# A change to a kernel

A Trainium2 kernel in raw Bass. Each change is traced through the code before it is run; then its result is given, and at the end why.

## The inputs

The reference program's inputs, by name, type and shape:

~~~text
dense_ctx: float32 [2048, 16]
ids: int32 [2048, 32]
tbl_0: float32 [12500, 16]
tbl_1: float32 [1000, 16]
tbl_2: float32 [1250, 16]
tbl_3: float32 [1000, 16]
tbl_4: float32 [1000, 16]
tbl_5: float32 [12500, 16]
tbl_6: float32 [1250, 16]
tbl_7: float32 [125000, 16]
tbl_8: float32 [125000, 16]
tbl_9: float32 [12500, 16]
tbl_10: float32 [12500, 16]
tbl_11: float32 [1000, 16]
tbl_12: float32 [1250, 16]
tbl_13: float32 [125000, 16]
tbl_14: float32 [1250, 16]
tbl_15: float32 [125000, 16]
tbl_16: float32 [1250, 16]
tbl_17: float32 [125000, 16]
tbl_18: float32 [1000, 16]
tbl_19: float32 [1250, 16]
tbl_20: float32 [1250, 16]
tbl_21: float32 [1250, 16]
tbl_22: float32 [1250, 16]
tbl_23: float32 [1000, 16]
tbl_24: float32 [1000, 16]
tbl_25: float32 [1250, 16]
tbl_26: float32 [12500, 16]
tbl_27: float32 [125000, 16]
tbl_28: float32 [12500, 16]
tbl_29: float32 [125000, 16]
tbl_30: float32 [125000, 16]
tbl_31: float32 [125000, 16]
W_top1: float32 [512, 512]
b_top1: float32 [512]
W_top2: float32 [512, 256]
b_top2: float32 [256]
W_top3: float32 [256, 1]
~~~

## The kernel

This version passes the check below.

~~~python
from contextlib import ExitStack
import concourse.bass as bass
from concourse import mybir
P = 128
B, F, D = 2048, 32, 16
N_DENSE, H1, H2 = 16, 512, 256
N_PAIRS = F * (F - 1) // 2
TILES = B // P
CHUNKS = (N_PAIRS + N_DENSE) // P
LAST = N_PAIRS - (CHUNKS - 1) * P
F32 = mybir.dt.float32
BF16 = mybir.dt.bfloat16
F16 = mybir.dt.float16
I32 = mybir.dt.int32
ALU = mybir.AluOpType
ACT = mybir.ActivationFunctionType
AX = mybir.AxisListType
VOCABS = [12500, 1000, 1250, 1000, 1000, 12500, 1250, 125000, 125000, 12500, 12500, 1000, 1250, 125000, 1250, 125000,
          1250, 125000, 1000, 1250, 1250, 1250, 1250, 1000, 1000, 1250, 12500, 125000, 12500, 125000, 125000, 125000]
SMALL = [f for f in range(F) if VOCABS[f] == 1250] + [f for f in range(F) if VOCABS[f] == 1000]
LARGE = [f for f in range(F) if f not in SMALL]
FIELDS = SMALL + LARGE
S = len(SMALL)
TENS = sum(VOCABS[f] == 1250 for f in SMALL)
EIGHTS = S - TENS
ROWS = 125
CANDS = [VOCABS[f] // ROWS for f in SMALL]
CAND_AT = [sum(CANDS[:i]) for i in range(S + 1)]
N_CANDS = CAND_AT[S]
SLOTS = max(CANDS)
FAR = -2.0 ** 126
ROUNDS = [(0, 3), (3, 3), (6, 2), (8, 2), (10, 4), (14, 3)]
PARTS = 3
SUB = 16
EVEN = ROWS // 16 * 16
STRETCHES = [(0, 9), (9, 8)]
TURNED = 4
GROUPS = [7, 5, 3]
GROUP_AT = [S + sum(GROUPS[:g]) for g in range(len(GROUPS) + 1)]
SHIFTS = (S - 1) // 2
CIRCLES = [(GROUPS[0] - 1) // 2, (GROUPS[1] - 1) // 2, 0]
SMALL_PLACE = SHIFTS
PLACES = [SHIFTS + GROUP_AT[g] + sum(CIRCLES[:g + 1]) for g in range(len(GROUPS))]
N_PLACES = SHIFTS + F + sum(CIRCLES)
PAIR_AT = [0, S * SHIFTS]
for g_, n_ in enumerate(GROUPS):
    PAIR_AT.append(PAIR_AT[-1] + n_ * GROUP_AT[g_])
    PAIR_AT.append(PAIR_AT[-1] + n_ * (n_ - 1) // 2)
TURN_SUMS = 3
SUM_AT = TURN_SUMS * P
N_SUMS = N_PAIRS - SUM_AT
LAST_PIECES = [(1, 0, 3), (1, 3, 2), (2, 0, 1), (2, 1, 1), (2, 2, 1)]
def mlp_input_rows():
    rows = []
    def pair(i, j):
        a, b = sorted((FIELDS[i], FIELDS[j]))
        rows.append(a * (2 * F - a - 1) // 2 + b - a - 1)
    for k in range(SHIFTS, 0, -1):
        for i in range(S):
            pair(i, (i - k) % S)
    for a, n, circle in zip(GROUP_AT, GROUPS, CIRCLES):
        for j in range(a, a + n):
            for i in range(a):
                pair(j, i)
        if circle:
            for k in range(circle, 0, -1):
                for i in range(n):
                    pair(a + i, a + (i - k) % n)
        else:
            for k in range(1, n):
                for i in range(n - k):
                    pair(a + i, a + i + k)
    assert sorted(rows) == list(range(N_PAIRS))
    return rows + list(range(N_PAIRS, N_PAIRS + N_DENSE))
def runs_of(fields):
    runs = []
    for pos, f in enumerate(fields):
        if runs and runs[-1][1] + runs[-1][2] == f:
            runs[-1][2] += 1
        else:
            runs.append([pos, f, 1])
    return runs
def dlrm_tower(nc, dense, ids, small_ids, ids_dram, tables, w1, b1, w2, b2, w3, out):
    with ExitStack() as ctx:
        def sb(name, shape, dt=F32):
            return ctx.enter_context(nc.sbuf_tensor(name, shape, dt))
        def sem(name):
            return ctx.enter_context(nc.semaphore(name))
        emb = sb("emb", [P, TILES, N_PLACES * D])
        idx = sb("idx", [P, TILES, F], I32)
        tab = sb("tab", [ROWS, N_CANDS * D])
        parts = sb("parts", [ROWS, PARTS, N_CANDS * D], BF16)
        ids_flat = sb("ids_flat", [P, S, SUB], I32)
        groups_int = sb("groups_int", [P, S, SUB], I32)
        groups_f16 = sb("groups_f16", [P, S, SUB], F16)
        gids = sb("gids", [P, 2, S * P], F16)
        distance = sb("distance", [ROWS, S * P], BF16)
        onehot = sb("onehot", [ROWS, 2, S, P], BF16)
        row_int = sb("row_int", [P, 1], I32)
        row = sb("row", [P, 1])
        minus_row = sb("minus_row", [P, 1])
        row_ten_int = sb("row_ten_int", [P, 1], I32)
        row_ten = sb("row_ten", [P, 1])
        one = sb("one", [P, 1])
        scrap = sb("scrap", [P, 1])
        cand_int = sb("cand_int", [P, SLOTS], I32)
        field_int = sb("field_int", [P, TENS, SLOTS], I32)
        place_int = sb("place_int", [P, TENS * SLOTS], I32)
        same_field = sb("same_field", [P, TENS * SLOTS])
        same_place = sb("same_place", [P, TENS * SLOTS])
        others = sb("others", [P, TENS * SLOTS], BF16)
        far_ten = sb("far_ten", [P, TENS * D * SLOTS], BF16)
        far_eight = sb("far_eight", [P, EIGHTS * D * CANDS[TENS]], BF16)
        tenth = sb("tenth", [P, TILES, F], I32)
        of_ten = sb("of_ten", [P, TILES, F])
        of_eight = sb("of_eight", [P, TILES, F], I32)
        mask = sb("mask", [P, TILES, S * SLOTS], BF16)
        named_ten = sb("named_ten", [P, B], BF16)
        named_eight = sb("named_eight", [P, B], BF16)
        prod = sb("prod", [P, N_PAIRS * D])
        z_last = sb("z_last", [P, 2, (CHUNKS - TURN_SUMS) * P])
        zT = sb("zT", [P, 2, CHUNKS, P])
        h1T = sb("h1T", [P, H1 // P, P])
        h2T = sb("h2T", [P, H2 // P, P])
        y = sb("y", [1, B])
        w1_sb = sb("w1_sb", [P, CHUNKS, H1])
        w2_sb = sb("w2_sb", [P, H1 // P, H2])
        w3_sb = sb("w3_sb", [P, H2 // P])
        b1_sb = sb("b1_sb", [P, H1 // P])
        b2_sb = sb("b2_sb", [P, H2 // P])
        ident = sb("ident", [P, P])
        ident_bf = sb("ident_bf", [P, P], BF16)
        bank = ctx.enter_context(nc.psum_tensor("bank", [P, 8, 512], F32))
        Z_BANK, E_BANK, H1_BANK, H2_BANK, LOOK_BANK = 0, 2, 3, 5, 6
        Y_COL = 2 * P
        END_H1_BANK, END_H2_BANK = (3, 4, 6, 7), (5, 0)
        CAND_BANK, CAND_COL = 3, 400
        WAKE_BANK, WAKES = 5, 12
        TURN_BANK = [(6, 7), (3, 4), (5, 3), (4, 5)]
        first_ids_loaded = sem("first_ids_loaded")
        ids_loaded = sem("ids_loaded")
        flat_loaded = sem("flat_loaded")
        w_loaded = sem("w_loaded")
        dense_loaded = [sem(f"dense_loaded{i}") for i in range(2)]
        ident_zeroed = sem("ident_zeroed")
        ident_ready = sem("ident_ready")
        ident_bf_ready = sem("ident_bf_ready")
        iotas_made = sem("iotas_made")
        ones_made = sem("ones_made")
        consts_made = sem("consts_made")
        row_steps = sem("row_steps")
        others_steps = sem("others_steps")
        groups_steps = sem("groups_steps")
        groups_stored = sem("groups_stored")
        gids_loaded = [sem(f"gids_loaded{i}") for i in range(2)]
        cand_steps = sem("cand_steps")
        masks_made = sem("masks_made")
        awake = sem("awake")
        mask_turned = sem("mask_turned")
        named_made = sem("named_made")
        tab_loaded = [sem(f"tab_loaded{i}") for i in range(len(ROUNDS))]
        tab_copied = sem("tab_copied")
        first_rest = sem("first_rest")
        second_part = sem("second_part")
        parts_made = sem("parts_made")
        first_onehot = sem("first_onehot")
        distance_made = sem("distance_made")
        onehot_made = sem("onehot_made")
        looked = sem("looked")
        picked = sem("picked")
        wrapped = sem("wrapped")
        landed = [[sem(f"landed{g}_{i}") for i in range(2)] for g in range(len(GROUPS))]
        last_landed = [sem(f"last_landed{i}") for i in range(len(LAST_PIECES))]
        e_copied = sem("e_copied")
        made = sem("made")
        last_made = sem("last_made")
        summed = sem("summed")
        z_summed = sem("z_summed")
        z_copied = sem("z_copied")
        h1_ready = sem("h1_ready")
        h1_done = sem("h1_done")
        h1_end = sem("h1_end")
        h2_ready = sem("h2_ready")
        h2_done = sem("h2_done")
        h2_end = sem("h2_end")
        y_ready = sem("y_ready")
        y_copied = sem("y_copied")
        stored = sem("stored")
        dense_v = dense.rearrange("(t p) m -> p t m", p=P)
        scratch = ids_dram[0:1, :, :].rearrange("k f b -> (k f b)")
        def cols_of(r):
            first, n = ROUNDS[r]
            return slice(CAND_AT[first] * D, CAND_AT[first + n] * D)
        def width_of(r):
            first, n = ROUNDS[r]
            return (CAND_AT[first + n] - CAND_AT[first]) * D
        def emb_at(t, place, n):
            return emb[:, bass.ds(t, 1), place * D:(place + n) * D]
        def strided(a, dims):
            return bass.AP(tensor=a.tensor, offset=a.offset, ap=[a.ap[0]] + dims)
        SMALL_STEP, GROUP0_STEP, CIRCLE0_STEP, GROUP1_STEP, CIRCLE1_STEP, BANK_STEP, LAST_STEP = range(7)
        GROUP_STEPS = [GROUP0_STEP, GROUP1_STEP, BANK_STEP]
        STEPS = 7
        COPIES = 3
        LAST_TILE = TILES - 1
        def steps_done(t, step):
            return STEPS * t + step + 1
        def copies_done(t, copy):
            return COPIES * t + copy + 1
        def chunks_done(t, c):
            return CHUNKS * t + c + 1
        SUMS = 2
        def sums_done(t, k):
            return SUMS * t + k + 1
        def rounds_done(t, r):
            return len(ROUNDS) * t + r + 1
        def stretches_done(t, k):
            return len(STRETCHES) * (t - 1) + k + 1
        block = ctx.enter_context(nc.Block())
        def load_tables(eng, r, skip=0, count=None):
            first, n = ROUNDS[r]
            for i in range(first + skip, first + (count or n)):
                rows = tables[SMALL[i]].rearrange("(p x) d -> p (x d)", x=CANDS[i])
                at = slice(CAND_AT[i] * D, CAND_AT[i + 1] * D)
                eng.dma_start(tab[0:EVEN, at], rows[0:EVEN, :]).then_inc(tab_loaded[r], 16)
                eng.dma_start(tab[EVEN:ROWS, at], rows[EVEN:ROWS, :]).then_inc(tab_loaded[r], 16)
        @block.sync
        def _(sp):
            sp.dma_start(ids_flat[:], small_ids.rearrange("f (p n) -> p f n", n=SUB)).then_inc(flat_loaded, 16)
            load_tables(sp, 0)
            def load_gids(t):
                sp.dma_start(gids[:, t % 2, :], scratch[t * S * P:(t + 1) * S * P].rearrange("(o x) -> o x", o=1)
                             .to_broadcast([P, S * P])).then_inc(gids_loaded[t % 2], 16)
            def load_dense(t):
                sp.dma_start(z_last[:, t % 2, N_SUMS:N_SUMS + N_DENSE], dense_v[:, t, :]
                             ).then_inc(dense_loaded[t % 2], 16)
            sp.wait_ge(groups_steps, 4)
            sp.dma_start(scratch.rearrange("(p x) -> p x", p=P), groups_f16[:].rearrange("p f n -> p (f n)")
                         ).then_inc(groups_stored, 16)
            load_tables(sp, 2)
            load_tables(sp, 4, 0, 2)
            sp.wait_ge(groups_stored, 16)
            load_gids(0)
            load_tables(sp, 4, 2)
            load_tables(sp, 5)
            load_gids(1)
            load_dense(0)
            load_dense(1)
            sp.dma_start(w1_sb[:], w1.rearrange("(c p) n -> p c n", p=P)).then_inc(w_loaded, 16)
            sp.dma_start(w2_sb[:], w2.rearrange("(c p) n -> p c n", p=P)).then_inc(w_loaded, 16)
            sp.dma_start(w3_sb[:], w3).then_inc(w_loaded, 16)
            sp.dma_start(b1_sb[:], b1).then_inc(w_loaded, 16)
            sp.dma_start(b2_sb[:], b2).then_inc(w_loaded, 16)
            sp.wait_ge(first_onehot, 1)
            load_gids(2)
            for t in range(2, TILES):
                if t + 1 < TILES:
                    sp.wait_ge(distance_made, stretches_done(t - 1, len(STRETCHES) - 1))
                    load_gids(t + 1)
                sp.wait_ge(summed, chunks_done(t - 2, CHUNKS - 1))
                load_dense(t)
            out_row = out.rearrange("b o -> o b")
            sp.wait_ge(y_copied, TILES)
            sp.dma_start(out_row[:, 0:LAST_TILE * P], y[:, 0:LAST_TILE * P]).then_inc(stored, 16)
            sp.wait_ge(y_copied, TILES + 1)
            sp.dma_start(out_row[:, LAST_TILE * P:B], y[:, LAST_TILE * P:B]).then_inc(stored, 16)
            sp.wait_ge(stored, 32)
        @block.gpsimd
        def _(pool):
            nc.gpsimd.iota(row_int[:], pattern=[[1, 1]], base=0, channel_multiplier=1).then_inc(iotas_made, 1)
            nc.gpsimd.iota(cand_int[:], pattern=[[1, SLOTS]], base=0, channel_multiplier=0).then_inc(iotas_made, 1)
            nc.gpsimd.iota(field_int[:], pattern=[[1, TENS], [0, SLOTS]], base=0, channel_multiplier=0
                           ).then_inc(iotas_made, 1)
            nc.gpsimd.iota(place_int[:], pattern=[[1, TENS * SLOTS]], base=0, channel_multiplier=0
                           ).then_inc(iotas_made, 1)
            nc.gpsimd.memset(ident[:], 0.0).then_inc(ident_zeroed, 1)
            pool.wait_ge(ident_zeroed, 1)
            nc.gpsimd.affine_select(out=ident[:], in_=ident[:], compare_op=ALU.not_equal, fill=1.0, base=0,
                                    pattern=[[-1, P]], channel_multiplier=1).then_inc(ident_ready, 1)
            pool.wait_ge(first_ids_loaded, 16)
            for t in range(TILES):
                if t == 1:
                    pool.wait_ge(ids_loaded, 16)
                for g, n in enumerate(GROUPS):
                    if t >= 2:
                        pool.wait_ge(made, steps_done(t - 2, GROUP_STEPS[g]))
                    for i in range(n):
                        f = FIELDS[GROUP_AT[g] + i]
                        at = (PLACES[g] + i) * D
                        done = landed[g][t % 2]
                        if t == LAST_TILE:
                            for k, (group, first, count) in enumerate(LAST_PIECES):
                                if group == g and first <= i < first + count:
                                    done = last_landed[k]
                        nc.gpsimd.indirect_dma_start(
                            emb[:, t, at:at + D], None, tables[f],
                            bass.IndirectOffsetOnAxis(ap=idx[:, t, f:f + 1], axis=0)
                        ).then_inc(done, 16)
        @block.vector
        def _(dve):
            nc.vector.memset(one[:], 1.0).then_inc(ones_made, 1)
            nc.vector.memset(y[:, 0:1], 0.0).then_inc(y_copied, 1)
            nc.vector.memset(y[:, 1:2], 0.0).then_inc(h1_done, 2)
            dve.wait_ge(iotas_made, 4)
            nc.vector.tensor_copy(row[:], row_int[:]).then_inc(row_steps, 1)
            nc.vector.tensor_scalar(minus_row[:], row_int[:], -1.0, None, ALU.mult).then_inc(consts_made, 1)
            nc.vector.tensor_copy(bank[:, CAND_BANK, CAND_COL:CAND_COL + SLOTS], cand_int[:]).then_inc(consts_made, 1)
            nc.vector.tensor_scalar(row_ten_int[:], row_int[:], 6554, None, ALU.mult).then_inc(row_steps, 1)
            dve.wait_ge(row_steps, 2)
            nc.vector.tensor_scalar(row_ten_int[:], row_ten_int[:], 16, None, ALU.logical_shift_right
                                    ).then_inc(row_steps, 1)
            dve.wait_ge(row_steps, 3)
            nc.vector.tensor_copy(row_ten[:], row_ten_int[:]).then_inc(row_steps, 1)
            dve.wait_ge(row_steps, 4)
            nc.vector.tensor_scalar(same_field[:], field_int[:].rearrange("p f c -> p (f c)"), row_ten[:], FAR,
                                    ALU.is_equal, ALU.mult).then_inc(others_steps, 1)
            nc.vector.tensor_scalar(same_place[:], place_int[:], row[:], -FAR, ALU.is_equal, ALU.mult
                                    ).then_inc(others_steps, 1)
            dve.wait_ge(others_steps, 2)
            nc.vector.tensor_tensor(others[:], same_field[:], same_place[:], ALU.add).then_inc(others_steps, 1)
            dve.wait_ge(others_steps, 3)
            for far, fields, n in ((far_ten, TENS, SLOTS), (far_eight, EIGHTS, CANDS[TENS])):
                nc.vector.tensor_copy(far[:].rearrange("p (f d c) -> p f d c", d=D, c=n),
                                      strided(others[:], [[SLOTS, fields], [0, D], [1, n]])).then_inc(others_steps, 1)
            dve.wait_ge(ident_ready, 1)
            nc.vector.tensor_copy(ident_bf[:], ident[:]).then_inc(ident_bf_ready, 1)
            dve.wait_ge(flat_loaded, 16)
            nc.vector.tensor_scalar(groups_int[:, 0:TENS, :], ids_flat[:, 0:TENS, :], 6554, None, ALU.mult
                                    ).then_inc(groups_steps, 1)
            nc.vector.tensor_scalar(groups_int[:, TENS:S, :], ids_flat[:, TENS:S, :], 3, None,
                                    ALU.logical_shift_right).then_inc(groups_steps, 1)
            dve.wait_ge(groups_steps, 2)
            nc.vector.tensor_scalar(groups_int[:, 0:TENS, :], groups_int[:, 0:TENS, :], 16, None,
                                    ALU.logical_shift_right).then_inc(groups_steps, 1)
            dve.wait_ge(groups_steps, 3)
            nc.vector.tensor_copy(groups_f16[:], groups_int[:]).then_inc(groups_steps, 1)
            def candidates(first, end, steps):
                tiles = slice(first, end)
                nc.vector.tensor_scalar(tenth[:, tiles, :], idx[:, tiles, :], 6554, None, ALU.mult
                                        ).then_inc(cand_steps, 1)
                nc.vector.tensor_scalar(of_eight[:, tiles, :], idx[:, tiles, :], 7, None, ALU.bitwise_and)
                dve.wait_ge(cand_steps, steps + 1)
                nc.vector.tensor_scalar(tenth[:, tiles, :], tenth[:, tiles, :], 16, None, ALU.logical_shift_right
                                        ).then_inc(cand_steps, 1)
                dve.wait_ge(cand_steps, steps + 2)
                nc.vector.scalar_tensor_tensor(out=of_ten[:, tiles, :], in0=tenth[:, tiles, :], scalar=-10.0,
                                               in1=idx[:, tiles, :], op0=ALU.mult, op1=ALU.add
                                               ).then_inc(cand_steps, 1)
                dve.wait_ge(cand_steps, steps + 3)
                for at0, fields, cand in ((0, SMALL[0:TENS], of_ten), (TENS, SMALL[TENS:S], of_eight)):
                    for pos, f, count in runs_of(fields):
                        at = (at0 + pos) * SLOTS
                        c = cand[:, tiles, f:f + count]
                        number = bank[:, CAND_BANK, CAND_COL:CAND_COL + SLOTS]
                        nc.vector.tensor_tensor(
                            mask[:, tiles, at:at + count * SLOTS].rearrange("p t (f c) -> p t f c", c=SLOTS),
                            strided(c, [c.ap[1], c.ap[2], [0, SLOTS]]),
                            strided(number, [[0, end - first], [0, count], [1, SLOTS]]), ALU.is_equal
                        ).then_inc(masks_made, 1)
            dve.wait_ge(first_ids_loaded, 16)
            dve.wait_ge(ids_loaded, 16)
            dve.wait_ge(consts_made, 2)
            candidates(0, TURNED, 0)
            def rest_after_first(r):
                dve.wait_ge(tab_copied, 2 * r + 2)
                left = bank[0:ROWS, r, 0:width_of(r)]
                nc.vector.tensor_tensor(left, left, parts[:, 0, cols_of(r)], ALU.subtract).then_inc(first_rest, 1)
            def third_part(r):
                dve.wait_ge(second_part, r + 1)
                nc.vector.tensor_tensor(parts[:, 2, cols_of(r)], bank[0:ROWS, r, 0:width_of(r)],
                                        parts[:, 1, cols_of(r)], ALU.subtract).then_inc(parts_made, 1)
            def onehot_of_first():
                dve.wait_ge(gids_loaded[0], 16)
                nc.vector.tensor_scalar(onehot[:, 0, :, :].rearrange("p f (j n) -> p f j n", n=SUB),
                                        gids[0:ROWS, 0, :].rearrange("p (j f n) -> p f j n", f=S, n=SUB),
                                        row[0:ROWS, :], None, ALU.is_equal).then_inc(first_onehot, 1)
            def pick(t, r, look_bank=None):
                dve.wait_ge(looked, rounds_done(t, r))
                first, n = ROUNDS[r]
                from_bank = LOOK_BANK + r % 2 if look_bank is None else look_bank
                nc.vector.tensor_reduce(
                    emb_at(t, SMALL_PLACE + first, n).rearrange("p a x -> p (a x)"),
                    bank[:, from_bank, 0:width_of(r)].rearrange("p (x c) -> p x c", c=CANDS[first]),
                    AX.X, ALU.max).then_inc(picked, 1)
            def small_products(t, after=True):
                dve.wait_ge(e_copied, copies_done(t, 0))
                dve.wait_ge(wrapped, t + 1)
                if after:
                    dve.wait_ge(summed, chunks_done(t - 1, 1))
                nc.vector.tensor_tensor(
                    prod[:, 0:PAIR_AT[1] * D].rearrange("p (k x) -> p k x", k=SHIFTS),
                    strided(bank[:, E_BANK, 0:S * D], [[0, SHIFTS], [1, S * D]]),
                    strided(emb_at(t, 0, SHIFTS + S), [[D, SHIFTS], [1, S * D]]), ALU.mult).then_inc(made, 1)
            def group_with_before(t, g, first, n):
                a = GROUP_AT[g]
                at = PAIR_AT[1 + 2 * g] + first * a
                return nc.vector.tensor_tensor(
                    prod[:, at * D:(at + n * a) * D].rearrange("p (j i d) -> p j i d", j=n, d=D),
                    strided(emb_at(t, PLACES[g] + first, n), [[D, n], [0, a], [1, D]]),
                    strided(bank[:, E_BANK, 0:a * D], [[0, n], [D, a], [1, D]]), ALU.mult)
            def circle(t, g):
                a, n, k = GROUP_AT[g], GROUPS[g], CIRCLES[g]
                at = PAIR_AT[2 + 2 * g]
                return nc.vector.tensor_tensor(
                    prod[:, at * D:(at + k * n) * D].rearrange("p (k x) -> p k x", k=k),
                    strided(bank[:, E_BANK, a * D:(a + n) * D], [[0, k], [1, n * D]]),
                    strided(emb_at(t, PLACES[g] - k, k + n), [[D, k], [1, n * D]]), ALU.mult)
            def last_group_inside(t):
                g = len(GROUPS) - 1
                at = PAIR_AT[2 + 2 * g]
                for k in range(1, GROUPS[g]):
                    n = GROUPS[g] - k
                    last = nc.vector.tensor_tensor(
                        prod[:, at * D:(at + n) * D],
                        strided(emb_at(t, PLACES[g], n), [[1, n * D]]),
                        strided(emb_at(t, PLACES[g] + k, n), [[1, n * D]]), ALU.mult)
                    at += n
                return last
            def sum_pairs(t, place, first, end):
                nc.vector.tensor_reduce(z_last[:, place, first - SUM_AT:end - SUM_AT],
                                        prod[:, first * D:end * D].rearrange("p (a d) -> p a d", d=D),
                                        AX.X, ALU.add).then_inc(z_summed, 1)
            def window(t, place, lands, before=1, look=True, last=False):
                small_products(t, before > 0)
                if before == 0:
                    candidates(TURNED, TILES, 3)
                if look:
                    pick(t + 1, 0)
                    pick(t + 1, 1)
                dve.wait_ge(landed[0][place], lands * 16 * GROUPS[0])
                group_with_before(t, 0, 0, GROUPS[0]).then_inc(made, 1)
                if look:
                    pick(t + 1, 2)
                    pick(t + 1, 3)
                dve.wait_ge(e_copied, copies_done(t, 1))
                if before > 0:
                    dve.wait_ge(summed, chunks_done(t - 1, TURN_SUMS - 1))
                    dve.wait_ge(z_summed, sums_done(t - 1, 1))
                circle(t, 0).then_inc(made, 1)
                if last:
                    return
                dve.wait_ge(landed[1][place], lands * 16 * GROUPS[1])
                group_with_before(t, 1, 0, GROUPS[1]).then_inc(made, 1)
                if look:
                    pick(t + 1, 4)
                    pick(t + 1, 5)
                dve.wait_ge(e_copied, copies_done(t, 2))
                circle(t, 1).then_inc(made, 1)
                dve.wait_ge(made, steps_done(t, CIRCLE1_STEP))
                if before > 1:
                    dve.wait_ge(summed, chunks_done(t - 2, CHUNKS - 1))
                sum_pairs(t, place, SUM_AT, PAIR_AT[5])
                dve.wait_ge(landed[2][place], lands * 16 * GROUPS[2])
                group_with_before(t, 2, 0, GROUPS[2]).then_inc(made, 1)
                last_group_inside(t).then_inc(made, 1)
                dve.wait_ge(made, steps_done(t, LAST_STEP))
                sum_pairs(t, place, PAIR_AT[5], N_PAIRS)
            def last_fields(t, place):
                def piece(k):
                    g, first, n = LAST_PIECES[k]
                    dve.wait_ge(last_landed[k], 16 * n)
                    return group_with_before(t, g, first, n)
                row2 = GROUP_AT[2]
                dve.wait_ge(summed, chunks_done(t - 2, CHUNKS - 1))
                piece(0)
                piece(1).then_inc(made, 1)
                dve.wait_ge(e_copied, copies_done(t, 2))
                circle(t, 1)
                piece(2).then_inc(last_made, 1)
                dve.wait_ge(last_made, 1)
                sum_pairs(t, place, SUM_AT, PAIR_AT[5] + row2)
                piece(3)
                piece(4)
                last_group_inside(t).then_inc(last_made, 1)
                dve.wait_ge(last_made, 2)
                sum_pairs(t, place, PAIR_AT[5] + row2, N_PAIRS)
            rest_after_first(0)
            for r in range(len(ROUNDS)):
                if r + 1 < len(ROUNDS):
                    rest_after_first(r + 1)
                third_part(r)
                if r == 2:
                    onehot_of_first()
                if r > 2:
                    pick(0, r - 3, look_bank=r - 3)
            for r in range(len(ROUNDS) - 3, len(ROUNDS)):
                pick(0, r, look_bank=r)
            window(0, 0, 1, before=0)
            window(1, 1, 1, before=1)
            with dve.Fori(0, (TILES - 4) // 2) as j:
                window(2 * j + 2, 0, j + 2, before=2)
                window(2 * j + 3, 1, j + 2, before=2)
            window(TILES - 2, 0, TILES // 2, before=2)
            window(LAST_TILE, 1, TILES // 2, before=2, look=False, last=True)
            last_fields(LAST_TILE, 1)
            t = LAST_TILE
            dve.wait_ge(w_loaded, 80)
            for k, n in enumerate((1, 3)):
                dve.wait_ge(h1_ready, 4 * t + n + 1)
                nc.vector.tensor_scalar(h1T[:, n, :], bank[:, END_H1_BANK[n], 0:P], b1_sb[:, n:n + 1], 0.0,
                                        ALU.add, ALU.max).then_inc(h1_end, 1)
            dve.wait_ge(h2_ready, t + 2)
            nc.vector.tensor_scalar(h2T[:, 1, :], bank[:, END_H2_BANK[1], 0:P], b2_sb[:, 1:2], 0.0,
                                    ALU.add, ALU.max).then_inc(h2_end, 1)
        @block.tensor
        def _(pe):
            n_masks = len(runs_of(SMALL[0:TENS])) + len(runs_of(SMALL[TENS:S]))
            def wake():
                for k in range(WAKES):
                    mm = nc.tensor.matmul(bank[:, WAKE_BANK, :], ident_bf[:], far_ten[:, 0:512], start=True, stop=True)
                mm.then_inc(awake, 1)
            def turn_masks(k):
                for b, rows, first in ((TURN_BANK[k][0], TENS * SLOTS, 0),
                                       (TURN_BANK[k][1], EIGHTS * SLOTS, TENS * SLOTS)):
                    for i in range(TURNED):
                        mm = nc.tensor.matmul(bank[0:rows, b, i * P:(i + 1) * P],
                                              mask[:, k * TURNED + i, first:first + rows], ident_bf[:],
                                              start=True, stop=True)
                    mm.then_inc(mask_turned, 1)
            def look_up(t, place, r, look_bank=None):
                first, n = ROUNDS[r]
                to_bank = LOOK_BANK + r % 2 if look_bank is None else look_bank
                for i in range(first, first + n):
                    at = (CAND_AT[i] - CAND_AT[first]) * D
                    w = CANDS[i] * D
                    named, far, field, rows = ((named_ten, far_ten, i, TENS * SLOTS) if i < TENS else
                                               (named_eight, far_eight, i - TENS, EIGHTS * SLOTS))
                    look = bank[:, to_bank, at:at + w]
                    nc.tensor.matmul(look, named[0:rows, bass.ts(t, P)], far[0:rows, field * w:(field + 1) * w],
                                     start=True, stop=False)
                    for k in range(PARTS):
                        mm = nc.tensor.matmul(look, onehot[:, place, i, :],
                                              parts[:, k, CAND_AT[i] * D:CAND_AT[i + 1] * D],
                                              start=False, stop=(k == PARTS - 1))
                mm.then_inc(looked, 1)
            def look_up_rounds(t, place, rounds):
                for r in rounds:
                    if r == 0:
                        pe.wait_ge(onehot_made, stretches_done(t, len(STRETCHES) - 1))
                    pe.wait_ge(picked, rounds_done(t, r) - 2)
                    look_up(t, place, r)
            def sum_chunk(t, place, c, step):
                pe.wait_ge(made, steps_done(t, step))
                v = prod[:, c * P * D:(c + 1) * P * D].rearrange("p (a d) -> p d a", d=D)
                for d in range(D):
                    mm = nc.tensor.matmul(bank[:, Z_BANK + place, c * P:(c + 1) * P], v[:, d, :], ident[:],
                                          start=(d == 0), stop=(d == D - 1), is_transpose=True)
                mm.then_inc(summed, 1)
            def turn(place, c):
                at = (c - TURN_SUMS) * P
                nc.tensor.matmul(bank[:, Z_BANK + place, c * P:(c + 1) * P], z_last[:, place, at:at + P], ident[:],
                                 start=True, stop=True, is_transpose=True).then_inc(summed, 1)
            def turn_sums(t, place, loads):
                pe.wait_ge(z_summed, sums_done(t, SUMS - 1))
                pe.wait_ge(dense_loaded[place], loads * 16)
                turn(place, 3)
            def layer1(t, place, n):
                if n == 0:
                    pe.wait_ge(z_copied, t + 1)
                pe.wait_ge(h1_done, 4 * t + n + 1)
                for c in range(CHUNKS):
                    mm = nc.tensor.matmul(bank[:, H1_BANK + n % 2, 0:P], w1_sb[:, c, n * P:(n + 1) * P],
                                          zT[:, place, c, :], start=(c == 0), stop=(c == CHUNKS - 1))
                mm.then_inc(h1_ready, 1)
            def layer2(t):
                pe.wait_ge(y_copied, t + 1)
                pe.wait_ge(h1_done, 4 * t + 4 + 2)
                for m in range(H2 // P):
                    for c in range(H1 // P):
                        mm = nc.tensor.matmul(bank[:, H2_BANK, m * P:(m + 1) * P], w2_sb[:, c, m * P:(m + 1) * P],
                                              h1T[:, c, :], start=(c == 0), stop=(c == H1 // P - 1))
                mm.then_inc(h2_ready, 1)
            def layer3(t):
                pe.wait_ge(h2_done, 2 * t + 2)
                for c in range(H2 // P):
                    mm = nc.tensor.matmul(bank[0:1, H2_BANK, Y_COL:Y_COL + P], w3_sb[:, c:c + 1],
                                          h2T[:, c, :], start=(c == 0), stop=(c == H2 // P - 1))
                mm.then_inc(y_ready, 1)
            def window(t, place, loads, before=2, look=True, ahead=True):
                if before > 0:
                    sum_chunk(t - 1, 1 - place, 2, GROUP1_STEP)
                    turn_sums(t - 1, 1 - place, loads)
                if before > 1:
                    layer2(t - 2)
                if before > 0:
                    layer1(t - 1, 1 - place, 0)
                if before > 1:
                    layer3(t - 2)
                if look:
                    look_up_rounds(t + 1, 1 - place, (2, 3))
                sum_chunk(t, place, 0, SMALL_STEP)
                if before > 0:
                    layer1(t - 1, 1 - place, 1)
                else:
                    pe.wait_ge(masks_made, 2 * n_masks)
                    turn_masks(1)
                if look:
                    look_up_rounds(t + 1, 1 - place, (4, 5))
                if before == 0:
                    pe.wait_ge(named_made, 3)
                    turn_masks(2)
                sum_chunk(t, place, 1, CIRCLE0_STEP)
                if before > 0:
                    layer1(t - 1, 1 - place, 2)
                else:
                    pe.wait_ge(named_made, 6)
                    turn_masks(3)
                if ahead:
                    look_up_rounds(t + 2, place, (0,))
                if before > 0:
                    layer1(t - 1, 1 - place, 3)
                if ahead:
                    look_up_rounds(t + 2, place, (1,))
            pe.wait_ge(masks_made, n_masks)
            pe.wait_ge(ident_bf_ready, 1)
            turn_masks(0)
            pe.wait_ge(others_steps, 5)
            wake()
            pe.wait_ge(first_onehot, 1)
            pe.wait_ge(named_made, 2)
            for r in range(len(ROUNDS)):
                pe.wait_ge(parts_made, r + 1)
                look_up(0, 0, r, look_bank=r)
            look_up_rounds(1, 1, (0, 1))
            pe.wait_ge(ident_ready, 1)
            pe.wait_ge(w_loaded, 80)
            window(0, 0, 0, before=0)
            pe.wait_ge(named_made, 8)
            window(1, 1, 1, before=1)
            with pe.Fori(0, (TILES - 4) // 2) as j:
                window(2 * j + 2, 0, j + 1)
                window(2 * j + 3, 1, j + 2)
            window(TILES - 2, 0, TILES // 2 - 1, ahead=False)
            t = LAST_TILE
            sum_chunk(t - 1, 0, 2, GROUP1_STEP)
            layer2(t - 2)
            layer3(t - 2)
            turn_sums(t - 1, 0, TILES // 2)
            layer1(t - 1, 0, 0)
            layer1(t - 1, 0, 1)
            sum_chunk(t, 1, 0, SMALL_STEP)
            layer1(t - 1, 0, 2)
            layer1(t - 1, 0, 3)
            sum_chunk(t, 1, 1, CIRCLE0_STEP)
            layer2(t - 1)
            pe.wait_ge(picked, rounds_done(t, len(ROUNDS) - 1))
            def add_chunks(chunks):
                for c in chunks:
                    for n in range(H1 // P):
                        mm = nc.tensor.matmul(bank[:, END_H1_BANK[n], 0:P], w1_sb[:, c, n * P:(n + 1) * P],
                                              zT[:, 1, c, :], start=(c == 0), stop=(c == CHUNKS - 1))
                        if c == CHUNKS - 1:
                            mm.then_inc(h1_ready, 1)
            pe.wait_ge(z_copied, t + 1)
            add_chunks((0, 1))
            sum_chunk(t, 1, 2, GROUP1_STEP)
            layer3(t - 1)
            pe.wait_ge(z_copied, t + 2)
            add_chunks((2,))
            pe.wait_ge(z_summed, sums_done(t, 1))
            pe.wait_ge(dense_loaded[1], TILES // 2 * 16)
            turn(1, 3)
            pe.wait_ge(z_copied, t + 3)
            add_chunks((3,))
            pe.wait_ge(y_copied, t + 1)
            for m in range(H2 // P):
                for c in range(H1 // P):
                    if m == 0 and c % 2 == 0:
                        pe.wait_ge(h1_done, 4 * t + 2 + c // 2 + 1)
                    elif m == 0:
                        pe.wait_ge(h1_end, c // 2 + 1)
                    mm = nc.tensor.matmul(bank[:, END_H2_BANK[m], 0:P], w2_sb[:, c, m * P:(m + 1) * P],
                                          h1T[:, c, :], start=(c == 0), stop=(c == H1 // P - 1))
                mm.then_inc(h2_ready, 1)
            for c in range(H2 // P):
                if c == 0:
                    pe.wait_ge(h2_done, 2 * t + 1)
                else:
                    pe.wait_ge(h2_end, 1)
                mm = nc.tensor.matmul(bank[0:1, H2_BANK, Y_COL:Y_COL + P], w3_sb[:, c:c + 1],
                                      h2T[:, c, :], start=(c == 0), stop=(c == H2 // P - 1))
            mm.then_inc(y_ready, 1)
        @block.scalar
        def _(act):
            def second_part_of(r):
                act.wait_ge(first_rest, r + 1)
                nc.scalar.copy(parts[:, 1, cols_of(r)], bank[0:ROWS, r, 0:width_of(r)]).then_inc(second_part, 1)
            def first_part_of(r):
                act.wait_ge(tab_loaded[r], 2 * 16 * ROUNDS[r][1])
                c = CANDS[ROUNDS[r][0]]
                nc.scalar.copy(bank[0:ROWS, r, 0:width_of(r)].rearrange("p (f d c) -> p f d c", d=D, c=c),
                               tab[:, cols_of(r)].rearrange("p (f c d) -> p f d c", d=D, c=c)
                               ).then_inc(tab_copied, 1)
                act.wait_ge(tab_copied, 2 * r + 1)
                nc.scalar.copy(parts[:, 0, cols_of(r)], bank[0:ROWS, r, 0:width_of(r)]).then_inc(tab_copied, 1)
            def copy_named(k):
                for i, (named, rows) in enumerate(((named_ten, TENS * SLOTS), (named_eight, EIGHTS * SLOTS))):
                    act.wait_ge(mask_turned, 2 * k + i + 1)
                    nc.scalar.copy(named[0:rows, k * TURNED * P:(k + 1) * TURNED * P],
                                   bank[0:rows, TURN_BANK[k][i], :]).then_inc(named_made, 1)
            def distances(t, place, k, loads, after=True):
                first, n = STRETCHES[k]
                if k == 0:
                    act.wait_ge(gids_loaded[place], 16 * loads)
                    if after:
                        act.wait_ge(onehot_made, stretches_done(t - 1, len(STRETCHES) - 1))
                nc.scalar.activation(
                    distance[:, first * P:(first + n) * P].rearrange("p (f j n) -> p f j n", f=n, n=SUB),
                    gids[0:ROWS, place, :].rearrange("p (j f n) -> p f j n", f=S, n=SUB)[:, first:first + n, :, :],
                    ACT.Abs, bias=minus_row[0:ROWS, :]).then_inc(distance_made, 1)
            def onehots(t, place, k, after_look=True):
                first, n = STRETCHES[k]
                act.wait_ge(distance_made, stretches_done(t, k))
                if after_look and k == 0:
                    act.wait_ge(looked, rounds_done(t - 2, len(ROUNDS) - 1))
                nc.scalar.activation(onehot[:, place, first:first + n, :].rearrange("p f b -> p (f b)"),
                                     distance[:, first * P:(first + n) * P],
                                     ACT.Relu, bias=one[0:ROWS, :], scale=-1.0).then_inc(onehot_made, 1)
            def wrap(t):
                act.wait_ge(picked, rounds_done(t, len(ROUNDS) - 1))
                nc.scalar.copy(emb_at(t, 0, SHIFTS).rearrange("p a x -> p (a x)"),
                               emb_at(t, SMALL_PLACE + S - SHIFTS, SHIFTS).rearrange("p a x -> p (a x)")
                               ).then_inc(wrapped, 1)
            def copy_small(t, after=True):
                if after:
                    act.wait_ge(made, steps_done(t - 1, BANK_STEP))
                nc.scalar.copy(bank[:, E_BANK, 0:S * D], emb_at(t, SMALL_PLACE, S).rearrange("p a x -> p (a x)")
                               ).then_inc(e_copied, 1)
            def copy_group(t, g, read_step):
                act.wait_ge(made, steps_done(t, read_step))
                a, n, k = GROUP_AT[g], GROUPS[g], CIRCLES[g]
                nc.scalar.copy(bank[:, E_BANK, a * D:(a + n) * D],
                               emb_at(t, PLACES[g], n).rearrange("p a x -> p (a x)"))
                nc.scalar.copy(emb_at(t, PLACES[g] - k, k).rearrange("p a x -> p (a x)"),
                               emb_at(t, PLACES[g] + n - k, k).rearrange("p a x -> p (a x)")).then_inc(e_copied, 1)
            def copy_z(t, place):
                act.wait_ge(summed, chunks_done(t, CHUNKS - 1))
                nc.scalar.copy(zT[:, place, :, :],
                               bank[:, Z_BANK + place, :].rearrange("p (c b) -> p c b", c=CHUNKS)
                               ).then_inc(z_copied, 1)
            def relu1(t, n):
                act.wait_ge(h1_ready, 4 * t + n + 1)
                nc.scalar.activation(h1T[:, n, :], bank[:, H1_BANK + n % 2, 0:P], ACT.Relu,
                                     bias=b1_sb[:, n:n + 1]).then_inc(h1_done, 1)
            def relu2(t, m):
                act.wait_ge(h2_ready, t + 1)
                nc.scalar.activation(h2T[:, m, :], bank[:, H2_BANK, m * P:(m + 1) * P], ACT.Relu,
                                     bias=b2_sb[:, m:m + 1]).then_inc(h2_done, 1)
            def copy_y(t):
                act.wait_ge(y_ready, t + 1)
                act.nop(nofuse=True)
                nc.scalar.copy(y[0:1, bass.ts(t, P)], bank[0:1, H2_BANK, Y_COL:Y_COL + P]).then_inc(y_copied, 1)
            def window(t, place, loads, before=2, look=True, ahead=True):
                if ahead:
                    distances(t + 2, place, 0, loads)
                    distances(t + 2, place, 1, loads)
                if before > 0:
                    copy_z(t - 1, 1 - place)
                if before > 1:
                    relu2(t - 2, 0)
                    relu2(t - 2, 1)
                if before > 0:
                    relu1(t - 1, 0)
                if ahead:
                    onehots(t + 2, place, 0)
                copy_group(t, 0, GROUP0_STEP)
                if before == 0:
                    copy_named(1)
                if ahead:
                    onehots(t + 2, place, 1)
                if before > 0:
                    relu1(t - 1, 1)
                else:
                    copy_named(2)
                copy_group(t, 1, GROUP1_STEP)
                if before == 0:
                    copy_named(3)
                if look:
                    wrap(t + 1)
                if before > 0:
                    relu1(t - 1, 2)
                    relu1(t - 1, 3)
                if before > 1:
                    copy_y(t - 2)
                if look:
                    copy_small(t + 1)
            act.dma_start(idx[:, 0, :], ids[:, 0, :]).then_inc(first_ids_loaded, 16)
            act.dma_start(idx[:, 1:TILES, :], ids[:, 1:TILES, :]).then_inc(ids_loaded, 16)
            act.wait_ge(ones_made, 1)
            nc.scalar.activation(scrap[:], one[:], ACT.Relu)
            load_tables(act, 1)
            load_tables(act, 3)
            for r in range(len(ROUNDS)):
                if r == len(ROUNDS) - 1:
                    act.wait_ge(awake, 1)
                first_part_of(r)
                if r > 0:
                    second_part_of(r - 1)
                if r == 1:
                    copy_named(0)
            second_part_of(len(ROUNDS) - 1)
            act.wait_ge(consts_made, 1)
            distances(1, 1, 0, 1, after=False)
            distances(1, 1, 1, 1, after=False)
            wrap(0)
            copy_small(0, after=False)
            onehots(1, 1, 0, after_look=False)
            onehots(1, 1, 1, after_look=False)
            act.wait_ge(w_loaded, 80)
            window(0, 0, 2, before=0)
            window(1, 1, 2, before=1)
            with act.Fori(0, (TILES - 4) // 2) as j:
                window(2 * j + 2, 0, j + 3)
                window(2 * j + 3, 1, j + 3)
            window(TILES - 2, 0, 0, ahead=False)
            t = LAST_TILE
            relu2(t - 2, 0)
            relu2(t - 2, 1)
            copy_y(t - 2)
            copy_z(t - 1, 0)
            relu1(t - 1, 0)
            relu1(t - 1, 1)
            copy_group(t, 0, GROUP0_STEP)
            relu1(t - 1, 2)
            relu1(t - 1, 3)
            def copy_end(c, n):
                act.wait_ge(summed, chunks_done(t, c + n - 1))
                nc.scalar.copy(zT[:, 1, c:c + n, :],
                               bank[:, Z_BANK + 1, c * P:(c + n) * P].rearrange("p (c b) -> p c b", c=n)
                               ).then_inc(z_copied, 1)
            copy_end(0, 2)
            copy_group(t, 1, GROUP1_STEP)
            relu2(t - 1, 0)
            relu2(t - 1, 1)
            copy_end(2, 1)
            copy_y(t - 1)
            copy_end(3, 1)
            for n in (0, 2):
                act.wait_ge(h1_ready, 4 * t + n + 1)
                nc.scalar.activation(h1T[:, n, :], bank[:, END_H1_BANK[n], 0:P], ACT.Relu,
                                     bias=b1_sb[:, n:n + 1]).then_inc(h1_done, 1)
            act.wait_ge(h2_ready, t + 1)
            nc.scalar.activation(h2T[:, 0, :], bank[:, END_H2_BANK[0], 0:P], ACT.Relu,
                                 bias=b2_sb[:, 0:1]).then_inc(h2_done, 1)
            copy_y(t)
def kernel(**inputs):
    import numpy as np
    import concourse.bacc as bacc
    from concourse.bass_utils import run_bass_kernel_spmd
    nc = bacc.Bacc("TRN2", target_bir_lowering=False, num_devices=1)
    arrays = {}
    def given(name, a):
        a = np.ascontiguousarray(a)
        arrays[name] = a
        return nc.dram_tensor(name, a.shape, mybir.dt.from_np(a.dtype), kind="ExternalInput").ap()
    tables = [given(f"tbl_{f}", inputs[f"tbl_{f}"]) for f in range(F)]
    assert [inputs[f"tbl_{f}"].shape[0] for f in range(F)] == VOCABS
    small_ids = np.asarray(inputs["ids"]).T[SMALL]
    args = dict(small_ids=given("small_ids", small_ids), dense=given("dense", inputs["dense_ctx"]), ids=given("ids", np.asarray(inputs["ids"]).reshape(TILES, P, F).transpose(1, 0, 2)),
                tables=tables)
    args["w1"] = given("w1", np.asarray(inputs["W_top1"])[mlp_input_rows()])
    args["w2"] = given("w2", inputs["W_top2"])
    for short, name in (("b1", "b_top1"), ("b2", "b_top2"), ("w3", "W_top3")):
        args[short] = given(short, np.asarray(inputs[name]).reshape(-1, P).T)
    args["ids_dram"] = nc.dram_tensor("small_ids_f16", (2, len(SMALL), B), F16, kind="Internal").ap()
    out = nc.dram_tensor("y_out", (B, 1), F32, kind="ExternalOutput").ap()
    dlrm_tower(nc, out=out, **args)
    r = run_bass_kernel_spmd(nc, [arrays], core_ids=[0])
    return r.results[0]["y_out"]
~~~

## The check

Each version is built for the chip and then run in the instruction-level simulator with its race detector on. The run must end, and the outputs must be finite and agree with the reference within bounds. A version can fail by a data race, a semaphore race, a deadlock, NaN or inf, wrong values, a read of memory that it has not written, or a refusal by the build. The simulator fills memory that was never written with NaN and refuses most reads of bytes that still belong to an earlier tile.

## Change 1, to the kernel above

~~~diff
--- before.py
+++ after.py
@@ -37,6 +37,8 @@
 TURNED = 4
 GROUPS = [7, 5, 3]
 GROUP_AT = [S + sum(GROUPS[:g]) for g in range(len(GROUPS) + 1)]
+RUNS = [(0, 0, 4), (0, 4, 3), (1, 0, 3), (1, 3, 2), (2, 0, 3)]
+LEAVE_STEPS = 6
 SHIFTS = (S - 1) // 2
 CIRCLES = [(GROUPS[0] - 1) // 2, (GROUPS[1] - 1) // 2, 0]
 SMALL_PLACE = SHIFTS
@@ -169,7 +171,8 @@
         looked = sem("looked")
         picked = sem("picked")
         wrapped = sem("wrapped")
-        landed = [[sem(f"landed{g}_{i}") for i in range(2)] for g in range(len(GROUPS))]
+        leave = sem("leave")
+        landed = [[sem(f"landed{r}_{i}") for i in range(2)] for r in range(len(RUNS))]
         last_landed = [sem(f"last_landed{i}") for i in range(len(LAST_PIECES))]
         e_copied = sem("e_copied")
         made = sem("made")
@@ -216,6 +219,17 @@
             return len(ROUNDS) * t + r + 1
         def stretches_done(t, k):
             return len(STRETCHES) * (t - 1) + k + 1
+        def leaves_given(t, r):
+            return len(RUNS) * (t - 1) + r + 1
+        def run_landed(t, r):
+            group, first, n = RUNS[r]
+            if t == LAST_TILE and (group, first, n) in LAST_PIECES:
+                return last_landed[LAST_PIECES.index((group, first, n))], 16 * n
+            return landed[r][t % 2], 16 * n * (t // 2 + 1)
+        def wait_landed(dve, g, place, lands):
+            for r, (group, first, n) in enumerate(RUNS):
+                if group == g:
+                    dve.wait_ge(landed[r][place], lands * 16 * n)
         block = ctx.enter_context(nc.Block())
         def load_tables(eng, r, skip=0, count=None):
             first, n = ROUNDS[r]
@@ -253,12 +267,29 @@
             sp.dma_start(b2_sb[:], b2).then_inc(w_loaded, 16)
             sp.wait_ge(first_onehot, 1)
             load_gids(2)
+            def give_leave(t, r):
+                done, value = run_landed(t, r - 2) if r > 1 else run_landed(t - 1, len(RUNS) + r - 2)
+                sp.wait_ge(done, value)
+                for _ in range(LEAVE_STEPS - 1):
+                    sp.nop(nofuse=True)
+                sp.nop(nofuse=True).then_inc(leave, 1)
+            for r in range(len(RUNS)):
+                if r == 2:
+                    sp.wait_ge(distance_made, stretches_done(1, len(STRETCHES) - 1))
+                    load_gids(3)
+                give_leave(1, r)
             for t in range(2, TILES):
-                if t + 1 < TILES:
-                    sp.wait_ge(distance_made, stretches_done(t - 1, len(STRETCHES) - 1))
-                    load_gids(t + 1)
-                sp.wait_ge(summed, chunks_done(t - 2, CHUNKS - 1))
-                load_dense(t)
+                if t + 2 < TILES:
+                    sp.wait_ge(distance_made, stretches_done(t, len(STRETCHES) - 1))
+                    load_gids(t + 2)
+                if t > 2:
+                    sp.wait_ge(summed, chunks_done(t - 3, CHUNKS - 1))
+                    load_dense(t - 1)
+                for r in range(len(RUNS)):
+                    if t == LAST_TILE and r == 2:
+                        sp.wait_ge(summed, chunks_done(t - 2, CHUNKS - 1))
+                        load_dense(t)
+                    give_leave(t, r)
             out_row = out.rearrange("b o -> o b")
             sp.wait_ge(y_copied, TILES)
             sp.dma_start(out_row[:, 0:LAST_TILE * P], y[:, 0:LAST_TILE * P]).then_inc(stored, 16)
@@ -281,13 +312,15 @@
             for t in range(TILES):
                 if t == 1:
                     pool.wait_ge(ids_loaded, 16)
-                for g, n in enumerate(GROUPS):
-                    if t >= 2:
+                for r, (g, start, fields) in enumerate(RUNS):
+                    if t >= 2 and start == 0:
                         pool.wait_ge(made, steps_done(t - 2, GROUP_STEPS[g]))
-                    for i in range(n):
+                    if t >= 1:
+                        pool.wait_ge(leave, leaves_given(t, r))
+                    for i in range(start, start + fields):
                         f = FIELDS[GROUP_AT[g] + i]
                         at = (PLACES[g] + i) * D
-                        done = landed[g][t % 2]
+                        done = landed[r][t % 2]
                         if t == LAST_TILE:
                             for k, (group, first, count) in enumerate(LAST_PIECES):
                                 if group == g and first <= i < first + count:
@@ -427,7 +460,7 @@
                 if look:
                     pick(t + 1, 0)
                     pick(t + 1, 1)
-                dve.wait_ge(landed[0][place], lands * 16 * GROUPS[0])
+                wait_landed(dve, 0, place, lands)
                 group_with_before(t, 0, 0, GROUPS[0]).then_inc(made, 1)
                 if look:
                     pick(t + 1, 2)
@@ -439,7 +472,7 @@
                 circle(t, 0).then_inc(made, 1)
                 if last:
                     return
-                dve.wait_ge(landed[1][place], lands * 16 * GROUPS[1])
+                wait_landed(dve, 1, place, lands)
                 group_with_before(t, 1, 0, GROUPS[1]).then_inc(made, 1)
                 if look:
                     pick(t + 1, 4)
@@ -450,7 +483,7 @@
                 if before > 1:
                     dve.wait_ge(summed, chunks_done(t - 2, CHUNKS - 1))
                 sum_pairs(t, place, SUM_AT, PAIR_AT[5])
-                dve.wait_ge(landed[2][place], lands * 16 * GROUPS[2])
+                wait_landed(dve, 2, place, lands)
                 group_with_before(t, 2, 0, GROUPS[2]).then_inc(made, 1)
                 last_group_inside(t).then_inc(made, 1)
                 dve.wait_ge(made, steps_done(t, LAST_STEP))
~~~

### Trace

1. Hunks in order.
- Constants `RUNS` (five runs: 4, 3, 3, 2, 3 fields) and `LEAVE_STEPS`.
- Semaphores: new `leave`; `landed` goes from 3x2 to 5x2.
- Helpers `leaves_given`, `run_landed`, `wait_landed`.
- SP: a leave per run for tiles 1 to 15; the `load_gids` and `load_dense` calls move to other trips.
- Pool: loops over `RUNS`, waits on `leave`, increments `landed[r][t % 2]`.
- Vector: three waits become `wait_landed`. No buffer, bank or shape changes.

2. Do the runs cover the groups? `(0,0,4),(0,4,3)` covers 7 fields, `(1,0,3),(1,3,2)` covers 5, `(2,0,3)` covers 3. Pool uses `range(start, start + fields)` and `FIELDS[GROUP_AT[g] + i]`, with `at = (PLACES[g] + i) * D`. The same 15 gathers go out in the same order to the same bytes.

3. Semaphore totals on Vector. Tile 0 gives `landed[0][0]` 64, `landed[1][0]` 48, `landed[2][0]` 48, `landed[3][0]` 32 and `landed[4][0]` 48. Window(0) with lands=1 waits 64 and 48, then 48 and 32, then 48. In the loop with j=2, tile 6 is place 0 with lands=4. Tiles 0, 2, 4 and 6 make 4 increments per field, so run 0 waits 256 and gets 256. Tile 15 is place 1 with lands 8. Group 0 waits 512 and 384, and tiles 1, 3, ..., 15 give exactly those. With `last=True` the window returns before groups 1 and 2, whose tile 15 fields go to `last_landed`.

4. Tile 15 pieces: run 2 fields i=0..2 use `last_landed[0]` (48), run 3 uses `last_landed[1]` (32), and run 4 splits into pieces 2, 3 and 4 (16 each). `piece(k)` waits `16 * n`, which agrees.

5. Could `run_landed` name a sum that never comes at tile 15? Run 4 `(2,0,3)` is not in `LAST_PIECES`, so its branch would give `landed[4][1]` >= 384, while tile 15 adds nothing there. SP asks for tile 15 only at r=2, 3, 4, that is runs 0, 1 and 2: 512, 384 and `last_landed[0]` >= 48. Run 4 of tile 15 is never asked for, and r=0, 1 ask for tile 14 runs 3 and 4: 32*8=256 and 48*8=384, both reached by the eight even tiles.

6. Leave numbers. Tile 1 run 0 needs 1, tile 1 run 4 needs 5, tile 2 run 0 needs 6, and tile 15 run 4 needs 75. SP gives 5 for tile 1 and 5 for each of the tiles 2 to 15, 75 in all. Only the sixth nop increments, by 1. SP's wait on `done` stands before the nops in its own sequencer stream, and the nop signals no engine work, so the Trainium skill's PSUM page warning that a trailing nop is not a completion signal for dispatched work does not bite. The landing was itself waited at its full count.

7. First trips for deadlock. Pool issues tile 0 with no leave. SP waits `first_onehot` (Vector at r == 2, which needs gids 0 and the tables, nothing from tile 1's gathers), then `landed[3][0]` >= 32, and gives leave 1. It then waits `landed[4][0]` >= 48 and gives leave 2. At r=2 it waits `distance_made` >= 2: ACT's `distances(1, ...)` stand before window(0) and need only gids 1 and the constants. Leave 3 needs tile 1 run 0, released by leave 1. Leaves 4 and 5 need tile 1 runs 1 and 2, released by leaves 2 and 3. The lag of two runs closes no circle.

8. SP trip t=2 waits `distance_made` >= 4. ACT makes these at the head of window(0), from gids 2, already issued. Then gids 4 goes out. The leaves follow: tile 2 run 0 on Pool also waits `made` >= steps_done(0,1)=2, from Vector window(0), which uses tile 0 data and look-ups of tile 1. These need no leave of tile 2.

9. Middle trip t=8. `distance_made` >= stretches_done(8,1)=16 comes from ACT window(6). That needs window(5) finished, whose `copy_small(6)` waits `made` for tile 5's BANK_STEP, so tile 5 must have landed; its leaves came at trip 5. Then `summed` >= chunks_done(5,3)=24, from PE window(6), `turn_sums(5)`. That needs dense 5, issued at trip 6. Then dense 7 is issued, and PE first needs it in window(8). Leaves for tile 8 need landings of tiles 7 and 8, where Pool's `made` waits reach back to tile 6. Vector window(6) needs look-ups of tile 7, whose gids went out at trip 5. PE window(6) needs dense 5, out at trip 6. Every edge points to an earlier trip, so nothing closes.

10. Last trip t=15. No gids; `summed` >= chunks_done(12,3) lets dense 14 go. Leaves for runs 0 and 1 need tile 14 landings. At r=2, `summed` >= chunks_done(13,3)=56 comes from PE window(14), `turn_sums(13)`, with dense 13 issued at trip 14 and `z_summed` of tile 13. Vector window(13) needs tile 13 landings, none later, and look-ups of tile 14. Then dense 15 and the other leaves go. Vector needs runs 2 to 4 only in `last_fields`, after window(15). PE wants dense 14 in `turn_sums(t - 1, 0, 8)`: issued at the start of this trip. That closes too.

11. Are all loads still made? Gids: 0, 1, 2, then 3 inside tile 1, then 4 to 15 from t=2..13. Dense: 0, 1, then 2 to 14 from t=3..15, then 15. Each gids k waits `stretches_done(k - 2, 1)`, after both reads of that place by ACT; gids 2 waits `first_onehot`. Each dense k waits the turn of tile k-2, the last PE read of that half of `z_last`. No write comes before its readers.

12. Semaphore race on `landed`: could tile t+2's increments meet SP's wait for tile t? SP waits for tile t run r by trip t+1 at the latest, and Pool issues tile t+2 run r only after the trip t+2 leave, so that wait is past. For Vector, the run with `start == 0` waits `made` of tile t, and by then `wait_landed` has passed both runs of the group. Runs 1 and 3 have no own `made` wait, but Pool's stream has already passed their group's wait. Only one tile is in flight per semaphore. `leave` has a single incrementer in order.

13. Data race on `emb`: it is indexed `emb[:, t, ...]` with 16 separate tiles, so a gather overwrites no earlier tile. Vector reads each group after all its runs at full count; ACT's `copy_group` follows `made` of that group.

14. Legality: `nop(nofuse=True)` is already used on ACT, and here SP also chains `.then_inc(leave, 1)`. Whether the builder accepts this is not shown, but an instruction returning a handle is the normal form. Five more semaphores make 70, below the 256 on the core, of which some are reserved. `lands * 16 * n` keeps the expression form used in the loop; five products replace three. `t` on SP is a Python integer, and `run_landed` returns Python integers.

15. Weighing: the change only throttles the gathers and moves loads between trips. The riskiest new dependence is SP's mixed stream of leaves and loads. It is closed by the tail `if t == LAST_TILE and r == 2`, with dense t-1 placed ahead of tile t's leaves, and by the two-run lag. The riskiest read is Vector's group 0, closed by `dve.wait_ge(landed[r][place], lands * 16 * n)` over both runs. The forecast is a pass; the remaining doubt lies in the builder's handling of SP nops.

Verdict before the run: it passes the check (chance of passing: 91 in 100).

### Result

The version passed the check. It also gave the right result on a Trainium2 chip.

## Why change 1 passed

A near version failed with a semaphore race:

~~~text
SemaphoreRace: SP (I-92) waits for semaphore $144 landed2_0 >= 16, which can be met by Pool (I-725) (incremented it to 16) and also by Pool (I-731) (incremented it to 48): on hardware the wait may pass after either.
~~~

From that version to this one (the hunks that bear on the fault; 4 others are left out):

~~~diff
--- before.py
+++ after.py
@@ -38,5 +38,5 @@
 GROUPS = [7, 5, 3]
 GROUP_AT = [S + sum(GROUPS[:g]) for g in range(len(GROUPS) + 1)]
-RUN = 3
+RUNS = [(0, 0, 4), (0, 4, 3), (1, 0, 3), (1, 3, 2), (2, 0, 3)]
 LEAVE_STEPS = 6
 SHIFTS = (S - 1) // 2
@@ -173,5 +173,5 @@
         wrapped = sem("wrapped")
         leave = sem("leave")
-        landed = [[sem(f"landed{g}_{i}") for i in range(2)] for g in range(len(GROUPS))]
+        landed = [[sem(f"landed{r}_{i}") for i in range(2)] for r in range(len(RUNS))]
         last_landed = [sem(f"last_landed{i}") for i in range(len(LAST_PIECES))]
         e_copied = sem("e_copied")
@@ -220,15 +220,15 @@
         def stretches_done(t, k):
             return len(STRETCHES) * (t - 1) + k + 1
-        RUNS = len(LARGE) // RUN
-        def leaves_given(t, run):
-            return RUNS * (t - 1) + run + 1
-        def landing(t, run):
-            g = max(g for g in range(len(GROUPS)) if S + run * RUN >= GROUP_AT[g])
-            i = S + run * RUN - GROUP_AT[g]
-            if t == LAST_TILE:
-                for k, (group, first, count) in enumerate(LAST_PIECES):
-                    if group == g and first <= i < first + count:
-                        return last_landed[k], 16 * (i - first + 1)
-            return landed[g][t % 2], 16 * (t // 2 * GROUPS[g] + i + 1)
+        def leaves_given(t, r):
+            return len(RUNS) * (t - 1) + r + 1
+        def run_landed(t, r):
+            group, first, n = RUNS[r]
+            if t == LAST_TILE and (group, first, n) in LAST_PIECES:
+                return last_landed[LAST_PIECES.index((group, first, n))], 16 * n
+            return landed[r][t % 2], 16 * n * (t // 2 + 1)
+        def wait_landed(dve, g, place, lands):
+            for r, (group, first, n) in enumerate(RUNS):
+                if group == g:
+                    dve.wait_ge(landed[r][place], lands * 16 * n)
         block = ctx.enter_context(nc.Block())
         def load_tables(eng, r, skip=0, count=None):
@@ -268,15 +268,15 @@
             sp.wait_ge(first_onehot, 1)
             load_gids(2)
-            def give_leave(t, run):
-                done, value = landing(t, run - 1) if run else landing(t - 1, RUNS - 1)
+            def give_leave(t, r):
+                done, value = run_landed(t, r - 2) if r > 1 else run_landed(t - 1, len(RUNS) + r - 2)
                 sp.wait_ge(done, value)
                 for _ in range(LEAVE_STEPS - 1):
                     sp.nop(nofuse=True)
                 sp.nop(nofuse=True).then_inc(leave, 1)
-            for run in range(RUNS):
-                if run == 2:
+            for r in range(len(RUNS)):
+                if r == 2:
                     sp.wait_ge(distance_made, stretches_done(1, len(STRETCHES) - 1))
                     load_gids(3)
-                give_leave(1, run)
+                give_leave(1, r)
             for t in range(2, TILES):
                 if t + 2 < TILES:
@@ -313,18 +313,17 @@
                 if t == 1:
                     pool.wait_ge(ids_loaded, 16)
-                for g, n in enumerate(GROUPS):
-                    if t >= 2:
+                for r, (g, start, fields) in enumerate(RUNS):
+                    if t >= 2 and start == 0:
                         pool.wait_ge(made, steps_done(t - 2, GROUP_STEPS[g]))
-                    for i in range(n):
+                    if t >= 1:
+                        pool.wait_ge(leave, leaves_given(t, r))
+                    for i in range(start, start + fields):
                         f = FIELDS[GROUP_AT[g] + i]
                         at = (PLACES[g] + i) * D
-                        done = landed[g][t % 2]
+                        done = landed[r][t % 2]
                         if t == LAST_TILE:
                             for k, (group, first, count) in enumerate(LAST_PIECES):
                                 if group == g and first <= i < first + count:
                                     done = last_landed[k]
-                        place = GROUP_AT[g] + i - S
-                        if t > 0 and place % RUN == 0:
-                            pool.wait_ge(leave, leaves_given(t, place // RUN))
                         nc.gpsimd.indirect_dma_start(
                             emb[:, t, at:at + D], None, tables[f],
~~~

The easiest place to break is SP's new wait on gathers still in flight. The near version had one `landed` semaphore per group and place, and `landing` asked for `16 * (t // 2 * GROUPS[g] + i + 1)`. For tile 0, run 4, i is 0 and the value is 16, yet the three gathers of group 2 all raise `landed2_0`, to 48. That is the message: I-92 waits for 16, which I-725 or I-731 can meet.

The ground is in the message and on the DMA skill page: gathers in flight together complete in no fixed order. The rule that follows: a count shows that a given one has landed only if every increment that the wait does not count is ordered after the wait or after the increments that it counts.

Here each entry of `RUNS` has its own semaphore, and `run_landed` returns `16 * n * (t // 2 + 1)`, the whole run's sum. Leave 2 waits for `landed[4][0]` >= 48, which needs all three gathers. The next increments of that semaphore are tile 2's, behind `pool.wait_ge(leave, leaves_given(t, r))` with value 10, which SP gives later in its own stream. At tile 15, run 2 has `last_landed[0]` and waits for its full 48. That the near version would misbehave on a chip was not run.

The trace in hindsight. The forecast was right. Steps 3, 5 and 12 decided it: 3 and 5 recount the sums Vector and SP wait for as whole-run sums (512, 384, 256, 48), and 12 shows that tile t+2 cannot add to a semaphore before tile t's waits have passed. Step 12 asks only about a later tile; the near fault was a partial sum inside one tile, which the full counts of steps 3, 5 and 7 exclude. The recounts of 75 leaves, `distance_made` 2, 4 and 16, `summed` 24 and 56, and five added semaphores hold. Two sentences overstate, without touching the verdict. Step 13 says that Vector reads each group after all its runs: at tile 15, `last_fields` reads groups 1 and 2 piece by piece, each piece after its own `last_landed` count. Step 9 says that every edge points to an earlier trip: the leaves for runs 2 to 4 of tile 8 wait for runs 0 to 2 of the same tile, released by earlier leaves in the same trip. Step 14 rested on a guess that SP's `nop` accepts `.then_inc(leave, 1)`; the pass settles that.

To carry over. When a new wait throttles DMAs that share a completion semaphore, check that every increment on that semaphore which its value does not count is ordered after the wait or after the increments that it counts.
